# A change to a kernel

A Trainium2 kernel in raw Bass. Each change is traced through the code before it is run; then its result is given, and at the end why.

## The inputs

The reference program's inputs, by name, type and shape:

~~~text
x: float32 [4, 512, 256]
cond_256: float32 [4, 64]
L0_cond_Wqkv: float32 [768, 256]
L0_cond_bqkv: float32 [768]
L0_cond_Wout: float32 [256, 256]
L0_cond_bout: float32 [256]
L0_cond_Wc1: float32 [256, 320]
L0_cond_bc1: float32 [256]
L0_cond_Wc2: float32 [16, 256]
L0_cond_bc2: float32 [16]
L0_cond_We1: float32 [256, 64]
L0_cond_be1: float32 [256]
L0_cond_We2: float32 [256, 256]
L0_cond_be2: float32 [256]
L0_cond_ln_g: float32 [256]
L0_cond_ln_b: float32 [256]
L1_cond_q_right: float32 [4, 64]
L1_cond_spectral_gate: float32 [1, 1, 1, 64]
~~~

## The kernel

This version passes the check below. Parts that the changes do not touch are left out, as marked.

~~~python
from contextlib import ExitStack
import concourse.bass as bass
from concourse import mybir
ALU = mybir.AluOpType
ACT = mybir.ActivationFunctionType
AX_X = mybir.AxisListType.X
F32 = mybir.dt.float32
F32R = mybir.dt.float32r
P = 128
B, S, E = 4, 512, 256
H, HD, CD = 16, 16, 64
KT = E // P
IT = S // P
HG = 4
G = H // HG
GF = HG * HD
VW = 32
# ... lines 18 to 22 left out
MAX_ROW = TERMS * HD
HALF = P // 2
PAIRS = H // 2
K_LO, Q_LO = 0, 2
PER = G * IT * 2
# ... lines 28 to 31 left out
def pair_of(s):
    b, r = divmod(s, PER)
    return b, r // GS, s % IT, r % GS // IT
def step_of(b, g, j, pp):
# ... lines 36 to 43 stand in the diff
TWICE = tuple(s for s, n in enumerate(FIRST_TILES) if n == 2)
def smax_at(s):
    if s < len(FIRST_TILES):
        u = AHEAD + sum(FIRST_TILES[:s])
        return range(u, u + FIRST_TILES[s])
    return range(s + LEAD, min(s + LEAD + 1, STEPS))
# ... lines 50 to 95 stand in the diff
        k = job_bank(job)
# ... lines 97 to 109 stand in the diff
W64_E1, W64_C1, W64_COND, W64_QR, W64_GATE, W64_QUAT, W64_SIGN, W64_END = 0, 256, 512, 516, 520, 521, 553, 585
LEFT = [[(1, 0), (-1, 1), (-1, 2), (-1, 3)], [(1, 1), (1, 0), (-1, 3), (1, 2)],
        [(1, 2), (1, 3), (1, 0), (-1, 1)], [(1, 3), (-1, 2), (1, 1), (1, 0)]]
RIGHT = [[(1, 0), (1, 1), (1, 2), (1, 3)], [(-1, 1), (1, 0), (-1, 3), (1, 2)],
         [(-1, 2), (1, 3), (1, 0), (-1, 1)], [(-1, 3), (-1, 2), (1, 1), (1, 0)]]
# ... lines 115 to 129 stand in the diff
        wc2 = sb("wc2", [P, KT, VW])
        c64 = sb("c64", [CD, W64_END])
        row = sb("row", [P, ROW_END])
        frow = sb("frow", [B, FROW_END])
        col = sb("col", [P, COL_END])
        pe_tab = sb("pe_tab", [P, S])
# ... lines 136 to 143 stand in the diff
        stack = sb("stack", [P, 2, PAIRS, S], F32R)
        vals = sb("vals", [P, IT, H, VW])
        hT = sb("hT", [P, KT, S])
        zs = sb("zs", [P, P])
        ez = sb("ez", [P, IT, H])
        coh = sb("coh", [P, IT, H])
# ... lines 150 to 175 left out
        fexp = sb("fexp", [B, S])
        fpair = sb("fpair", [B, P])
# ... lines 178 to 184 stand in the diff
        def rows_of(b, n):
# ... lines 186 to 190 left out
        st_all = ctx.enter_context(nc.psum_tensor("st_ps", [P, 2, S], F32))
        o_ps = ctx.enter_context(nc.psum_tensor("o_ps", [P, S], F32))
        job_ps = [ctx.enter_context(nc.psum_tensor(f"job_ps{i}", [P, S], F32)) for i in range(2)] + [o_ps]
# ... lines 194 to 202 left out
        ld_col, ld_wqk, ld_wvc, ld_w64, ld_row = map(
            sem, ("ld_col", "ld_wqk", "ld_wvc", "ld_w64", "ld_row"))
        ld_frow = sem("ld_frow")
        ld_we2, ld_wc2, ld_ident, ld_pe, ld_wo = map(sem, ("ld_we2", "ld_wc2", "ld_ident", "ld_pe", "ld_wo"))
        ld_ones, ld_dbias = sem("ld_ones"), sem("ld_dbias")
        ld_wdir = [sem(f"ld_wdir{pp}") for pp in range(2)]
        ld_x, ld_tok = sem("ld_x"), sem("ld_tok")
# ... lines 210 to 215 stand in the diff
            sem, ("qk_f_done", "qk_hi_done", "qk_lo_done", "qk_written"))
        stack_loaded = [sem(f"stack_loaded{g}") for g in range(G)]
        ones_filled, warm_set = sem("ones_filled"), sem("warm_set")
        smax_filled, smax_reduced = sem("smax_filled"), sem("smax_reduced")
        max_rows_done, max_loaded = sem("max_rows_done"), sem("max_loaded")
        st_filled, exp_done, av_done, o_raw_done = map(sem, ("st_filled", "exp_done", "av_done", "o_raw_done"))
        v_new_done, v_ready, v_blank = sem("v_new_done"), sem("v_ready"), sem("v_blank")
        v_pairs_done, v_sum_done = sem("v_pairs_done"), sem("v_sum_done")
        h_ready, zs_done, ez_done, coh_done = map(sem, ("h_ready", "zs_done", "ez_done", "coh_done"))
        last_out_filled = sem("last_out_filled")
        norm_step, fvec_done, oT_ready = sem("norm_step"), sem("fvec_done"), sem("oT_ready")
        y_done, out_ready = sem("y_done"), sem("out_ready")
        out_stored = [sem(f"out_stored{n}") for n in range(2)]
        pool_step = sem("pool_step")
        map_spread, amap_done, wf_done = sem("map_spread"), sem("amap_done"), sem("wf_done")
        hE_done, fld_done, fpair_done, frecip_done = map(sem, ("hE_done", "fld_done", "fpair_done", "frecip_done"))
        fdev_done, fsq_done = sem("fdev_done"), sem("fsq_done")
        fpairT_done, fmax_done, fexp_done, fatt_done = map(
            sem, ("fpairT_done", "fmax_done", "fexp_done", "fatt_done"))
        fa_written, fa_loaded = sem("fa_written"), sem("fa_loaded")
        QK = ("q0", "k0", "q1", "k1")
        def read_out(job, b):
            n = int(job[-1]) if job[-1].isdigit() else 0
            if job in QK:
                return qk_f_done, 4 * b + QK.index(job) + 1
            for beside, r in with_maxima(b).items():
                if job == f"max{r}":
                    return {"z": zs_done, "zT": ez_done, "field": fvec_done}[beside], b + 1
            return {
                "v": (v_new_done, 2 * b + n + 1), "max": (max_rows_done, BP * b + n + 1),
                "coh": (h_ready, KT * b + n + 1), "z": (zs_done, b + 1),
                "tokens": (norm_step, 3 * (G * b + n) + 3), "back": (oT_ready, KT * b + n + 1),
                "out": (out_ready, IT * b + n + 1), "cond": (hE_done, 4), "field_pre": (fld_done, 1),
                "amap": (amap_done, n + 1), "field_pair": (fpairT_done, 1), "field_logits": (fexp_done, 1),
            }[job.rstrip("01234567")]
        def job_due(job, b, s):
            return JOB_AT.get((job, b)) == s
        def filled(eng, job, b):
            eng.wait_ge(job_filled[JOB_BANK[job, b]], filled_before((job, b)) + 1)
            return job_ps[JOB_BANK[job, b]]
        block = ctx.enter_context(nc.Block())
# ... lines 257 to 263 stand in the diff
            sp.wait_ge(ld_x_first[0], 16)
# ... lines 265 to 281 stand in the diff
            def write_hi(b, n, side):
                if b:
                    for g in (2 * n, 2 * n + 1):
                        wait(sp, stack_loaded[g], 32 * (b if g else b - 1))
# ... lines 286 to 294 left out
            def read_stack(b, g):
                wait(sp, st_filled, 2 * (PER * (b - 1) + GS * (g + 1)) if b else 0)
                sp.wait_ge(qk_written, 64 * (2 * b + g // 2 + 1))
                for a in range(2):
                    first = g % 2 * HG + 2 * a
                    src = scratch[g // 2].rearrange("a t (r h) s -> (t r) a h s", h=P // HD)
                    sp.dma_start(stack[a * HALF:a * HALF + MAX_ROW, :, 2 * g:2 * g + 2, :].bitcast(F32),
                                 src[:, :, first:first + 2, :]).then_inc(stack_loaded[g], 16)
            def load_maxima(p):
                sp.wait_ge(max_rows_done, p + 1)
                wait(sp, st_filled, 2 * IT * (p - BP + 1))
                for a in range(2):
                    at = a * HALF + MAX_ROW
                    sp.dma_start(stack[at:at + 1, 0, p % BP, :].bitcast(F32).rearrange("o (i p) -> o i p", p=P),
                                 max_rows[a * IT:(a + 1) * IT, :].bitcast(F32)).then_inc(max_loaded, 16)
            def load_field(b):
                wait(sp, oT_ready, KT * b)
                sp.dma_start(fa_now[:, :], fa_rows[b:b + 1].to_broadcast([P, S])).then_inc(fa_loaded, 16)
            def store(b, half):
                sp.wait_ge(out_ready, IT * b + 2 * half + 2)
# ... lines 315 to 320 stand in the diff
            load_maxima(0)
            sp.wait_ge(ld_ones, 16)
            for a in range(2):
                at = a * HALF + MAX_ROW
                sp.dma_start(stack[at:at + 1, 1, GP:PAIRS].bitcast(F32),
                             ones_copy.rearrange("o (n s) -> o n s", s=S)).then_inc(ones_filled, 16)
# ... lines 327 to 330 left out
            load_x(1)
            sp.dma_start(wc2[:, :, :], wc2T.rearrange("(k p) n -> p k n", p=P)).then_inc(ld_wc2, 16)
            load_maxima(1)
            read_stack(0, 2)
# ... lines 335 to 347 stand in the diff
            write_lo(1, 0, 1)
# ... lines 349 to 355 left out
            write_lo(1, 1, 1)
# ... lines 357 to 362 stand in the diff
            load_field(0)
            for b in range(1, B):
                more = b < B - 1
                load_maxima(BP * b + 1)
                read_stack(b, 3)
# ... lines 368 to 373 stand in the diff
                    write_hi(b + 1, 0, 1)
# ... lines 375 to 386 stand in the diff
                    write_hi(b + 1, 1, 1)
                    write_lo(b + 1, 1, 1)
                load_maxima(BP * b + 5)
                if more:
# ... lines 391 to 393 left out
                if more:
                    read_stack(b + 1, 2)
                store(b - 1, 0)
                if not more:
# ... lines 398 to 403 stand in the diff
                sp.wait_ge(out_stored[n], 16 * B)
        @block.gpsimd
        def _(pool):
            count = [0]
            def chain(ins):
                ins.then_inc(pool_step, 1)
                count[0] += 1
# ... lines 411 to 421 stand in the diff
                pool.wait_ge(qk_f_done, 4 * b + 2 * n + side + 1)
# ... lines 423 to 432 left out
            def sum_values(b):
                pool.wait_ge(v_new_done, 2 * (b + 1))
                wait(pool, fvec_done, b)
                nc.gpsimd.tensor_tensor(v_sum[:, :, :], v_new[:, 0:2], v_new[:, 2:4], ALU.add).then_inc(v_pairs_done, 1)
                pool.wait_ge(v_pairs_done, b + 1)
                nc.gpsimd.tensor_tensor(v_sum[:, 0], v_sum[:, 0], v_sum[:, 1], ALU.add).then_inc(v_sum_done, 1)
            def values(b, g):
                pool.wait_ge(v_new_done, 2 * (b + 1))
                wait(pool, av_done, IT * (G * (b - 1) + g + 1) if b else 0)
                src = v_new[:, :, g * GF:(g + 1) * GF].rearrange("p i (h d) -> p i h d", h=HG)
                part = vals[:, :, g * HG:(g + 1) * HG]
                nc.gpsimd.tensor_tensor(part[:, :, :, 0:HD], src, part[:, :, :, HD:HD + 1]
                                        .to_broadcast([P, IT, HG, HD]), ALU.mult).then_inc(v_ready, 1)
# ... lines 446 to 457 left out
            def y_product(b, k):
                if k == 0:
                    wait(pool, out_stored[b % 2], 32 * (b // 2))
                dst, a, s = y_parts(y[:, b % 2], tmp, x_tok[:, :, :], IT)[k]
                chain(nc.gpsimd.tensor_tensor(dst, a, s, ALU.mult))
            def y_sum(b, k):
                ins = nc.gpsimd.tensor_tensor(y[:, b % 2], y[:, b % 2], tmp, ALU.add)
                if k == 3:
                    ins.then_inc(y_done, 1)
                    pool.wait_ge(y_done, b + 1)
                else:
                    chain(ins)
            nc.gpsimd.memset(vals[:, :, :, :], 0.0).then_inc(v_blank, 1)
            chain(nc.gpsimd.memset(n_half[:, :], -0.5))
# ... lines 472 to 481 stand in the diff
            q_T = c64[:, W64_COND:W64_GATE].rearrange("d (n c) -> d n c", n=2)
# ... lines 483 to 544 left out
            pool.wait_ge(ld_row, 16)
            for b in range(B):
                more = b + 1 < B
                if b and more:
# ... lines 549 to 591 stand in the diff
            def qk_first(n, side):
                ps = filled(act, QK[2 * n + side], 0)
                m = COL_BQK + 2 * side + n
                nc.scalar.activation(rows_of(0, n)[1][:, side, :], ps[:, :], ACT.Identity,
                                     bias=col[:, m:m + 1]).then_inc(qk_hi_done, 1)
                qk_plain(0, n, side)
            def qk_plain(b, n, side):
                ps = filled(act, QK[2 * n + side], b)[:, :]
                if b:
                    act.wait_ge(qk_lo_done, 4 * b + 2 * n + side - 1)
                m = COL_BQK + 2 * side + n
                nc.scalar.activation(rows_of(b, n)[0][:, side, :], ps, ACT.Identity,
                                     bias=col[:, m:m + 1]).then_inc(qk_f_done, 1)
            def max_row(b, r):
# ... lines 606 to 611 left out
                wait(act, max_loaded, 32 * p)
                nc.scalar.activation(max_rows[:, :], ps[0:2 * IT, 0:P], ACT.Copy, scale=-1.0).then_inc(max_rows_done, 1)
# ... lines 614 to 654 left out
            def exponentials(s):
                act.wait_ge(st_filled, 2 * (s + 1))
                if s >= RING:
                    b, g, j, _ = pair_of(s - RING)
                    act.wait_ge(av_done, IT * (G * b + g) + j + 1)
# ... lines 660 to 669 left out
            def read_jobs(s):
                for b in range(B):
# ... lines 672 to 676 left out
                    if job_due("field_pair", b, s):
                        field_turned()
                    if job_due("field_logits", b, s):
# ... lines 680 to 707 stand in the diff
            direct_high(1, 1)
            qk_first(1, 0)
            qk_first(1, 1)
# ... lines 711 to 724 left out
        def _(dve):
# ... lines 726 to 731 left out
            def values(b, half):
                ps = filled(dve, f"v{half}", b)
                if half == 0:
                    wait(dve, v_ready, G * b)
                    wait(dve, v_sum_done, b)
                if b == 0:
                    dve.wait_ge(ld_row, 16)
                nc.vector.tensor_tensor(
                    v_new[:, 2 * half:2 * half + 2, :], ps[:, :].rearrange("p (i e) -> p i e", i=2),
                    row[:, ROW_BV:ROW_BV + E].unsqueeze(1).to_broadcast([P, 2, E]), ALU.add).then_inc(v_new_done, 1)
# ... lines 742 to 776 left out
            def reduce_scores(u):
                b, g, pp, i = smax_of(u)
                for a in range(2):
                    v = 2 * u + a
                    at = a * IT + i
# ... lines 782 to 792 left out
            def read_jobs(s):
                for b in range(B):
# ... lines 795 to 806 left out
                    for i in range(IT):
                        if job_due(f"out{i}", b, s):
                            output(b, i)
                    for half in range(2):
                        if job_due(f"v{half}", b, s):
# ... lines 812 to 818 stand in the diff
            direct_low(0, 1)
# ... lines 820 to 838 left out
        def _(pe):
            def claim(job, b):
                if JOB_BEFORE[job, b] is None:
                    wait(pe, dir_lo_done, 3 if JOB_BANK[job, b] == 2 else 0)
# ... lines 843 to 879 stand in the diff
                    pe.wait_ge(warm_set, 1)
                c0 = (2 * pp + side) * P
                nc.tensor.matmul(direct_bank(pp, side), dbias[:, c0:c0 + P], warm[:, :], start=True, stop=False)
            def direct(pp, side, k):
# ... lines 884 to 887 left out
                c0 = (2 * pp + side) * P
                ins = nc.tensor.matmul(direct_bank(pp, side), w_dir[:, k, c0:c0 + P], x_raw[:, k, :], start=False,
                                       stop=(k == KT - 1))
                if k == KT - 1:
                    ins.then_inc(dir_filled, 1)
            def coherence_rows(b, ps):
                pe.wait_ge(h_ready, KT * (b + 1))
                if b == 0:
                    pe.wait_ge(ld_wc2, 16)
                for k in range(KT):
                    for i in range(IT):
                        ins = nc.tensor.matmul(ps[i * VW:(i + 1) * VW, :], wc2[:, k, :], hT[:, k, i * P:(i + 1) * P],
# ... lines 900 to 904 left out
            def field_out(b, ps):
                pe.wait_ge(v_sum_done, b + 1)
                for blk in range(KT):
                    ins = nc.tensor.matmul(ps[:, blk:blk + 1], v_sum[:, 0, blk * P:(blk + 1) * P],
                                           vals[:, 0, 0, HD:HD + 1], start=True, stop=True)
                return ins
            def maxima_rows(b, r):
                p = BP * b + r
                if p == 0:
                    pe.wait_ge(dir_lo_done, 2)
                    pe.wait_ge(ld_ident, 16)
                    ps, done = st_all[:, 1], maxA_filled
                else:
                    ps, done = claim(f"max{r}", b)
                pe.wait_ge(smax_reduced, 2 * IT * (p + 1))
                ins = nc.tensor.transpose(ps[0:2 * IT, 0:P], maxima[:, p % 4, :], ident[:, :])
# ... lines 921 to 980 left out
            def field_turned():
                ps, done = claim("field_pair", 0)
                pe.wait_ge(fpair_done, 1)
                nc.tensor.transpose(ps[:, 0:B], fpair[:, :], ident[0:B, 0:B]).then_inc(done, 1)
            def field_logits():
                ps, done = claim("field_logits", 0)
# ... lines 987 to 989 left out
            def scores_for_max(u):
                b, g, pp, i = smax_of(u)
                if b == 0 and g == 0:
                    pe.wait_ge(dir_lo_done, 2 * (pp + 1))
                elif u % GS == 0:
                    pe.wait_ge(stack_loaded[g], 32 * (b + 1 if g else b))
                wait(pe, smax_reduced, 2 * u + 2 - SMAX)
                for a in range(2):
                    at = a * HALF
                    nc.tensor.matmul(smax_all[:, (2 * u + a) % SMAX], stack[at:at + MAX_ROW, 0, 2 * g + pp, i * P:(i + 1) * P],
                                     stack[at:at + MAX_ROW, 1, 2 * g + pp, :],
                                     start=True, stop=True).then_inc(smax_filled, 1)
            def scores(s):
# ... lines 1003 to 1007 left out
                wait(pe, exp_done, st_before(s) + 1)
# ... lines 1009 to 1013 left out
                for a in range(2):
                    at = a * HALF
# ... lines 1016 to 1018 left out
            def weigh_values(n):
                b, g, j = n // (G * IT), n // IT % G, n % IT
                pe.wait_ge(exp_done, step_of(b, g, j, 1) + 1)
                if j == 0:
                    if n == 0:
                        pe.wait_ge(v_blank, 2)
                        pe.wait_ge(*read_out("v1", 0))
                    pe.wait_ge(v_ready, G * b + g + 1)
                    wait(pe, norm_step, 3 * (G * b + g))
                for h in range(HG):
                    a, pp = divmod(h, 2)
                    ins = nc.tensor.matmul(o_ps[h * VW:(h + 1) * VW, :], vals[:, j, HG * g + h, :],
# ... lines 1031 to 1040 stand in the diff
                        if job_due(f"max{r}", b, s):
                            maxima_rows(b, r)
                for b in range(B):
                    for g in range(G):
                        if job_due(f"tokens{g}", b, s):
                            by_tokens(b, g)
                    for blk in range(KT):
                        if job_due(f"back{blk}", b, s):
                            by_features(b, blk)
                if job_due("z", 0, s):
# ... lines 1051 to 1058 stand in the diff
                for n in range(2):
                    if job_due(f"amap{n}", 0, s):
                        map_rows(n)
                if job_due("field_pair", 0, s):
                    field_turned()
                if job_due("field_logits", 0, s):
                    field_logits()
                for b in range(B):
# ... lines 1067 to 1089 stand in the diff
            pe.wait_ge(dir_lo_done, 1)
            direct_bias_rows(1, 1)
# ... lines 1092 to 1111 stand in the diff
                jobs(s)
                if s in LAST_OUT_STEPS:
                    last_output(LAST_OUT_STEPS[s], 0)
            weigh_values(B * G * IT - 1)
# ... lines 1116 to 1119 left out
def kernel(x, cond_256, L0_cond_Wqkv, L0_cond_bqkv, L0_cond_Wout, L0_cond_bout, L0_cond_Wc1, L0_cond_bc1,
# ... lines 1121 to 1137 left out
    w64 = np.concatenate([f(L0_cond_We1).T, f(L0_cond_Wc1)[:, E:].T, q_left.T, q_right.T,
                          f(L1_cond_spectral_gate).reshape(CD, 1), parts.reshape(CD, 32), signs.reshape(CD, 32)],
# ... lines 1140 to 1145 stand in the diff
        for half in range(2):
            for t in range(TERMS):
                for pp in range(2):
                    placed[pp, :, half, t * HD:(t + 1) * HD] = a[:, 2 * half + pp]
        return placed.reshape(2 * E, -1)
    direct_bias = direct(bqkv).reshape(2, 2, 2, HALF)
# ... lines 1152 to 1155 left out
    rows = np.concatenate([bqkv[2 * E:], f(L0_cond_bout)])[None, :]
    frows = np.concatenate([f(L0_cond_be2), f(L0_cond_ln_g), f(L0_cond_ln_b)])[None, :]
    bc2, wc2 = zeros(IT, VW), zeros(VW, E)
    bc2[:, :H], wc2[:H] = f(L0_cond_bc2), f(L0_cond_Wc2)
# ... lines 1160 to 1167 stand in the diff
    }
    arrays = {name: np.ascontiguousarray(a) for name, a in arrays.items()}
# ... lines 1170 to 1174 left out
~~~

## The check

Each version is built for the chip and then run in the instruction-level simulator with its race detector on. The run must end, and the outputs must be finite and agree with the reference within bounds. A version can fail by a data race, a semaphore race, a deadlock, NaN or inf, wrong values, a read of memory that it has not written, or a refusal by the build. The simulator fills memory that was never written with NaN and refuses most reads of bytes that still belong to an earlier tile. The race detector takes semaphore waits and drains, with what follows from them, as order. Queue order serves between TensorE's matmuls and transposes, except in the row-tile case below; on another engine it does not order a compute instruction's write after an earlier compute instruction's read, whatever the distance. It also counts as data races, when nothing orders them, two engines on one PSUM bank and 32-partition quadrant, reads included; two matmuls from different row tiles of one tiling mode into one bank and quadrant; and two Pool instructions in which different Q7 cores both read or both write the same 16 partitions, the cores being counted from each operand's start partition. A wait on an engine's compute instruction covers its earlier compute instructions. Most reads of SBUF or PSUM bytes last written under another tensor's name are refused, padding included.

## Change 1, to the kernel above

~~~diff
--- before.py
+++ after.py
@@ -36,8 +36,8 @@
     return PER * b + GS * g + IT * pp + j
 def av_step(n):
     return GS * (n // IT) + IT + 1 + n % IT
-AHEAD = 6
-FIRST_TILES = (2, 0, 1, 1, 2, 1, 1, 2, 1, 2)
+AHEAD = 4
+FIRST_TILES = (2, 2, 1, 1, 2, 1, 1, 2, 1, 2)
 LEAD = AHEAD + sum(FIRST_TILES) - len(FIRST_TILES)
 GP = 2
 BP = G * GP
@@ -50,46 +50,57 @@
 def smax_of(u):
     b, r = divmod(u, PER)
     return b, r // GS, r % GS // IT, r % IT
-JOB_STEP = {"q0": 1 - PER, "k0": 4 - PER, "q1": 9 - PER, "k1": 12 - PER, "v0": 17 - PER, "v1": 20 - PER,
-            "coh0": 25 - PER, "coh1": 28 - PER, **{f"max{r}": IT * r - 5 for r in range(BP)},
-            "tokens0": 11, "tokens1": 19, "tokens2": 27, "tokens3": PER + 3, "back0": 27, "back1": PER + 11,
-            "out0": PER + 18, "out1": PER + 26, "out2": PER + 34, "out3": PER + 42}
-JOB_STEP_OF = {0: {"q0": -4, "k0": -3, "q1": -2, "k1": -1, "cond": -1, "v0": 0, "max1": 1, "v1": 1, "coh0": 2,
-                   "coh1": 3, "max2": 5, "z": 5, "amap0": 6, "max3": 8, "amap1": 10, "field_pre": 13,
-                   "field_pair": 21, "field_logits": 24, "back0": 35},
-               1: {"q0": 9 - PER, "k0": 12 - PER, "q1": 17 - PER, "k1": 18 - PER, "v0": 20 - PER, "coh0": 25 - PER,
-                   "v1": 26 - PER, "coh1": 28 - PER},
-               B - 2: {"back1": PER + 9, "out0": PER + 12, "out1": PER + 17, "out2": PER + 18, "out3": PER + 20},
-               B - 1: {"back0": 22}}
-FIRST = ("v0", "v1", "coh0", "coh1")
-RANK = ["cond", *(f"max{r}" for r in range(BP)), "tokens0", "tokens1", "tokens2", "tokens3", "back0", "back1", "z",
-        "field_pre", "amap0", "amap1", "field_pair", "field_logits", "out0", "out1", "out2", "out3",
-        "q0", "k0", "q1", "k1", "v0", "v1", "coh0", "coh1"]
-BANK_OF = {("cond", 0): 2, ("k0", 0): 1, ("k1", 0): 1, ("v1", 0): 2, ("coh1", 0): 1,
-           ("z", 0): 1, ("field_pre", 0): 1, ("max3", 0): 0, ("amap1", 0): 1, ("field_pair", 0): 1, ("field_logits", 0): 1,
-           ("k1", 1): 1, ("v1", 1): 1, ("back1", B - 1): 0}
+SLOTS = 4
+FIRST_PRODUCTS = ([(0, c, s) for k in (0, 2) for c in (0, 1) for s in (k, k + 1)] + [(1, 0, s) for s in range(SLOTS)])
+PRODUCTS = ([(0, 0, s) for s in range(SLOTS)] + [(1, 0, s) for s in range(SLOTS)] + [(0, 1, s) for s in range(SLOTS)])
+PAIR_OF = {"qk0": ("q0", "k0"), "qk1": ("q1", "k1"), "coh": ("coh0", "coh1")}
+PAIR_STEP = {"qk0": 1 - PER, "qk1": 9 - PER, "coh": 25 - PER}
+PAIR_PARTS = (2, 5, 5)
+PAIR_STEP_OF = {0: {"qk0": -4, "qk1": -2, "coh": 2}, 1: {"qk0": 10 - PER, "qk1": 17 - PER, "coh": 25 - PER}}
+VALUE_STEPS = (17 - PER, 18 - PER, 19 - PER, 20 - PER)
+VALUE_STEPS_OF = {0: (0, 0, 1, 1), 1: (20 - PER, 22 - PER, 29 - PER, 30 - PER)}
+JOB_STEP = {**{f"max{r}": IT * r - 5 for r in range(BP)},
+            "tokens0": 9, "tokens1": 17, "tokens2": 25, "tokens3": PER + 1, "back0": 22, "back1": PER + 6,
+            "out0": PER + 12, "out1": PER + 20, "out2": PER + 28, "out3": PER + 36}
+JOB_STEP_OF = {0: {"cond": -1, "max1": 2, "max2": 5, "z": 5, "amap0": 6, "max3": 8, "amap1": 8, "field_pre": 15,
+                   "field_pair": 22, "field_logits": 31, "back0": PER + 5},
+               B - 2: {"back1": PER + 6, "out0": PER + 10, "out1": PER + 12, "out2": PER + 18, "out3": PER + 20}}
+RANK = ["q0", "k0", "q1", "k1", "coh0", "coh1", "cond", *(f"max{r}" for r in range(BP)),
+        "tokens0", "tokens1", "tokens2", "tokens3", "back0", "back1", "z",
+        "field_pre", "amap0", "amap1", "field_pair", "field_logits", "out0", "out1", "out2", "out3", "v0", "v1"]
+BANK_OF = {("v1", 0): 2, ("max1", 0): 2, ("max2", 0): 0, ("max3", 0): 0, ("z", 0): 1, ("amap0", 0): 0, ("amap1", 0): 1,
+           ("field_pair", 0): 1, ("v1", 1): 0}
 def with_maxima(b):
-    return {"zT": 3, "field": 6} if b == 0 else {"z": 2, "zT": 3, "field": 6}
+    return {"zT": 3, "field": 6} if b == 0 else {"z": 1, "zT": 2, "field": 6}
+def pair_parts(pair, b):
+    first = PER * b + PAIR_STEP_OF.get(b, PAIR_STEP)[pair]
+    sizes = PAIR_PARTS if b else {"coh": (6, 6)}.get(pair, (12,))
+    return {first + i: range(sum(sizes[:i]), sum(sizes[:i + 1])) for i in range(len(sizes))}
+def value_steps(b):
+    return [PER * b + t for t in VALUE_STEPS_OF.get(b, VALUE_STEPS)]
 def job_steps():
-    when = {}
+    when, first = {}, {}
     for b in range(B):
         for name, t in {**JOB_STEP, **JOB_STEP_OF.get(b, {})}.items():
             if not (b == 0 and name == "max0") and not (b == B - 1 and name.startswith("out")):
-                when[name, b] = PER * b + t
-    return when
-JOB_AT = job_steps()
+                when[name, b] = first[name, b] = PER * b + t
+        for pair, names in PAIR_OF.items():
+            steps = pair_parts(pair, b)
+            for name in names:
+                first[name, b], when[name, b] = min(steps), max(steps)
+        for half in range(2):
+            first[f"v{half}", b], when[f"v{half}", b] = value_steps(b)[2 * half:2 * half + 2]
+    return when, first
+JOB_AT, JOB_FROM = job_steps()
 def job_rank(job):
-    at = JOB_AT[job]
-    return at, at in TWICE and job[0] not in FIRST, RANK.index(job[0])
+    return JOB_FROM[job], job not in (("v0", 0), ("v1", 0)), RANK.index(job[0])
 JOB_ORDER = sorted(JOB_AT, key=job_rank)
 LAST_OUT = STEPS - GS + 1
 LAST_OUT_STEPS = {LAST_OUT + i: i for i in range(IT)}
 WIDE = STEPS - LEAD + 2
 def job_bank(job):
-    name = job[0].rstrip("01234567")
-    if name == "max":
-        return BANK_OF.get(job, int(job[0][-1]) % 2)
-    return BANK_OF.get(job, {"tokens": 2, "back": 1, "out": 1}.get(name, 0))
+    name, n = job[0].rstrip("01234567"), int(job[0][-1]) if job[0][-1].isdigit() else 0
+    return BANK_OF.get(job, {"k": 1, "coh": n, "v": n, "max": (2, 1)[n % 2], "tokens": 2, "out": 2, "cond": 2}.get(name, 0))
 def job_banks():
     bank, before, last = {}, {}, {0: None, 1: None, 2: None}
     for job in JOB_ORDER:
@@ -97,13 +108,14 @@
         bank[job], before[job], last[k] = k, last[k], job
     return bank, before, last[1]
 JOB_BANK, JOB_BEFORE, LAST_IN_1 = job_banks()
-X_HIGH = {3: [(1, 0)], 4: [(1, 1)], **{PER * (b - 2) + 14 + 4 * k: [(b, k)] for b in range(2, B) for k in range(KT)}}
+X_HIGH = {5: [(1, 0)], 6: [(1, 1)], **{PER * (b - 1) - 3 + k: [(b, k)] for b in range(2, B) for k in range(KT)}}
 def filled_before(job):
     return sum(JOB_BANK[other] == JOB_BANK[job] for other in JOB_ORDER[:JOB_ORDER.index(job)])
 def st_pair(s):
     return 1 if s >= WIDE and (s - WIDE) % 2 else 0
 def st_before(s):
     return s - 2 if s >= WIDE + 1 else s - 1
+W_QK, W_COH, W_V, W_END = 0, 1024, 1536, 2048
 ROW_BV, ROW_BOUT, ROW_END = 0, 256, 512
 FROW_BE2, FROW_LNG, FROW_LNB, FROW_END = 0, 256, 512, 768
 COL_BQK, COL_BC1, COL_BE1, COL_LOW, COL_BC2, COL_END = 0, 4, 6, 8, 10, 11
@@ -115,15 +127,15 @@
 def wait(eng, sem, value):
     if value > 0:
         eng.wait_ge(sem, value)
-def build(nc, x, xT, wqkvT, wc1T, wdirT, wc2T, we2T, woutT, w64, rows, frows, cols, pe_table, identity, ones, direct_bias, out):
+def build(nc, x, xT, w_all, wdirT, wc2T, we2T, woutT, w64, rows, frows, cols, pe_table, identity, ones, direct_bias, out):
     with ExitStack() as ctx:
         def sb(name, shape, dt=F32):
             return ctx.enter_context(nc.sbuf_tensor(name, shape, dt))
         def sem(name):
             return ctx.enter_context(nc.semaphore(name))
-        w_raw = sb("w_raw", [P, KT, 1024])
-        w_hi = sb("w_hi", [P, KT, 1024], F32R)
-        w_lo = sb("w_lo", [P, KT, 1024], F32R)
+        w_raw = sb("w_raw", [P, W_END])
+        w_hi = sb("w_hi", [P, W_END], F32R)
+        w_lo = sb("w_lo", [P, W_END], F32R)
         we2 = sb("we2", [P, KT, E])
         wo = sb("wo", [P, KT, E])
         wf = sb("wf", [P, KT, E])
@@ -136,8 +148,8 @@
         ident = sb("ident", [P, P])
         x_tok = sb("x_tok", [P, IT, E])
         x_raw = sb("x_raw", [P, KT, S])
-        x_hi = sb("x_hi", [P, 2, KT, S], F32R)
-        x_lo = sb("x_lo", [P, 2, KT, S], F32R)
+        x_hi = sb("x_hi", [P, SLOTS, S], F32R)
+        x_lo = sb("x_lo", [P, SLOTS, S], F32R)
         qk_f = sb("qk_f", [P, 2, S])
         qk_hi = sb("qk_hi", [P, 2, S], F32R)
         qk_lo = sb("qk_lo", [P, 2, S], F32R)
@@ -178,7 +190,7 @@
         fpairT = sb("fpairT", [P, B])
         fvec = sb("fvec", [P, KT])
         fa_now = pe_tab
-        oT = w_raw[:, :, :].rearrange("p k n -> p (k n)").rearrange("p (b k s) -> p b k s", b=2, k=KT)
+        oT = w_raw[:, :].rearrange("p (b k s) -> p b k s", b=2, k=KT)
         second_f, second_hi, second_lo = (t.rearrange("p i e -> p (i e)").rearrange("p (a s) -> p a s", a=2)
                                           for t in (o_tok[:, :, :], x_tok[:, :, :], y[:, 1]))
         second_hi, second_lo = second_hi.bitcast(F32R), second_lo.bitcast(F32R)
@@ -210,6 +222,7 @@
         ld_x_first = [sem(f"ld_x_first{k}") for k in range(KT)]
         maxA_filled = sem("maxA_filled")
         w_hi_done, w_lo_done, x_hi_done, x_lo_done = map(sem, ("w_hi_done", "w_lo_done", "x_hi_done", "x_lo_done"))
+        x_hi_turned, x_lo_turned = sem("x_hi_turned"), sem("x_lo_turned")
         dir_filled, dir_hi_done, dir_lo_done = map(sem, ("dir_filled", "dir_hi_done", "dir_lo_done"))
         job_filled = [sem(f"job_filled{i}") for i in range(3)]
         qk_f_done, qk_hi_done, qk_lo_done, qk_written = map(
@@ -257,7 +270,6 @@
         @block.sync
         def _(sp):
             wdir = wdirT.rearrange("(k p) n -> p k n", p=P)
-            qk_w = wqkvT.rearrange("(k p) n -> p k n", p=P)
             sp.dma_start(dbias[:, :], direct_bias).then_inc(ld_dbias, 16)
             sp.dma_start(w_dir[:, :, 0:E], wdir[:, :, 0:E]).then_inc(ld_wdir[0], 16)
             sp.dma_start(col[:, :], cols).then_inc(ld_col, 16)
@@ -265,17 +277,22 @@
             sp.dma_start(w_dir[:, :, E:2 * E], wdir[:, :, E:2 * E]).then_inc(ld_wdir[1], 16)
             sp.dma_start(ones_copy, ones).then_inc(ld_ones, 16)
             sp.dma_start(ident[:, :], identity).then_inc(ld_ident, 16)
-            sp.dma_start(w_raw[:, :, 2 * E:3 * E], qk_w[:, :, 2 * E:3 * E]).then_inc(ld_wvc, 16)
-            sp.dma_start(w_raw[:, :, 3 * E:4 * E],
-                         wc1T[0:E, :].rearrange("(k p) n -> p k n", p=P)).then_inc(ld_wvc, 16)
-            sp.dma_start(c64[:, :], w64).then_inc(ld_w64, 16)
-            sp.dma_start(row[:, :], rows.to_broadcast([P, ROW_END])).then_inc(ld_row, 16)
+            sp.dma_start(w_raw[:, W_COH:W_END], w_all[:, W_COH:W_END]).then_inc(ld_wvc, 16)
             def load_x(b):
                 wait(sp, x_lo_done, b)
                 if b == 1:
                     sp.wait_ge(dir_filled, 4)
                 sp.dma_start(x_raw[:, :, :],
                              xT.rearrange("(k p) (b s) -> b p k s", p=P, b=B)[b]).then_inc(ld_x, 16)
+            def turn_x(done, value, part, turned):
+                sp.wait_ge(done, value)
+                for a in range(2):
+                    sp.dma_start(part[a * HALF:(a + 1) * HALF, KT:SLOTS].bitcast(F32),
+                                 part[(1 - a) * HALF:(2 - a) * HALF, 0:KT].bitcast(F32)).then_inc(turned, 16)
+            def turn_x_hi(b):
+                turn_x(x_hi_done, 2 * b + 2, x_hi, x_hi_turned)
+            def turn_x_lo(b):
+                turn_x(x_lo_done, b + 1, x_lo, x_lo_turned)
             def load_tokens(b):
                 wait(sp, y_done, b)
                 sp.dma_start(x_tok[:, :, :], x.rearrange("b (i p) e -> b p i e", p=P)[b]).then_inc(ld_tok, 16)
@@ -315,6 +332,10 @@
                 dst = out.rearrange("b (i p) e -> b p i e", p=P)[b]
                 sp.dma_start(dst[:, 2 * half:2 * half + 2, :],
                              y[:, b % 2, 2 * half:2 * half + 2, :]).then_inc(out_stored[b % 2], 16)
+            turn_x_hi(0)
+            turn_x_lo(0)
+            sp.dma_start(c64[:, :], w64).then_inc(ld_w64, 16)
+            sp.dma_start(row[:, :], rows.to_broadcast([P, ROW_END])).then_inc(ld_row, 16)
             for side in range(2):
                 write_hi(0, 0, side)
                 write_lo(0, 0, side)
@@ -335,13 +356,15 @@
             sp.dma_start(we2[:, :, :], we2T.rearrange("(k p) n -> p k n", p=P)).then_inc(ld_we2, 16)
             sp.dma_start(frow[:, :], frows.to_broadcast([B, FROW_END])).then_inc(ld_frow, 16)
             load_maxima(2)
+            turn_x_hi(1)
+            turn_x_lo(1)
             read_stack(0, 3)
+            load_x(2)
             sp.dma_start(wo[:, :, :], woutT.rearrange("(k p) n -> p k n", p=P)).then_inc(ld_wo, 16)
             sp.dma_start(pe_tab[:, :], pe_table).then_inc(ld_pe, 16)
             load_maxima(3)
             load_tokens(0)
             load_maxima(4)
-            load_x(2)
             write_hi(1, 0, 0)
             write_lo(1, 0, 0)
             write_hi(1, 0, 1)
@@ -357,6 +380,8 @@
             load_maxima(7)
             read_stack(1, 2)
             load_maxima(8)
+            turn_x_hi(2)
+            turn_x_lo(2)
             sp.wait_ge(fatt_done, 1)
             sp.dma_start(fa_rows, fexp[:, :]).then_inc(fa_written, 16)
             sp.wait_ge(fa_written, 16)
@@ -368,6 +393,8 @@
                 if b + 2 < B:
                     load_x(b + 2)
                 load_maxima(BP * b + 2)
+                if b >= 2:
+                    store(b - 2, 1)
                 if more:
                     write_hi(b + 1, 0, 0)
                     write_lo(b + 1, 0, 0)
@@ -375,12 +402,10 @@
                     write_lo(b + 1, 0, 1)
                 load_maxima(BP * b + 3)
                 load_tokens(b)
+                load_field(b)
                 if more:
                     read_stack(b + 1, 0)
-                load_field(b)
                 load_maxima(BP * b + 4)
-                if b >= 2:
-                    store(b - 2, 1)
                 if more:
                     write_hi(b + 1, 1, 0)
                     write_lo(b + 1, 1, 0)
@@ -398,6 +423,9 @@
                     store(b - 1, 1)
                 else:
                     load_maxima(BP * b + 8)
+                if b + 2 < B:
+                    turn_x_hi(b + 2)
+                    turn_x_lo(b + 2)
             for half in range(2):
                 store(B - 1, half)
             for n in range(2):
@@ -411,11 +439,11 @@
                 pool.wait_ge(pool_step, count[0])
             def w_low(n, c0, c1):
                 pool.wait_ge(w_hi_done, n + 1)
-                nc.gpsimd.tensor_tensor(w_lo[:, :, c0:c1], w_raw[:, :, c0:c1], w_hi[:, :, c0:c1].bitcast(F32),
+                nc.gpsimd.tensor_tensor(w_lo[:, c0:c1], w_raw[:, c0:c1], w_hi[:, c0:c1].bitcast(F32),
                                         ALU.subtract).then_inc(w_lo_done, 1)
             def x_low(b):
                 pool.wait_ge(x_hi_done, 2 * b + 2)
-                nc.gpsimd.tensor_tensor(x_lo[:, b % 2], x_raw[:, :, :], x_hi[:, b % 2].bitcast(F32),
+                nc.gpsimd.tensor_tensor(x_lo[:, 0:KT], x_raw[:, :, :], x_hi[:, 0:KT].bitcast(F32),
                                         ALU.subtract).then_inc(x_lo_done, 1)
             def qk_high(b, n, side):
                 qk_f_of, qk_hi_of, _ = rows_of(b, n)
@@ -472,10 +500,10 @@
             chain(nc.gpsimd.memset(n_ones[:, :], 1.0))
             pool.wait_ge(v_blank, 1)
             nc.gpsimd.memset(vals[:, :, :, HD:HD + 1], 1.0).then_inc(v_blank, 1)
-            w_low(0, 0, 2 * E)
+            w_low(0, W_QK, W_COH)
             qk_low(0, 0, 0)
             qk_low(0, 0, 1)
-            w_low(1, 2 * E, 4 * E)
+            w_low(1, W_COH, W_END)
             qk_low(0, 1, 0)
             qk_low(0, 1, 1)
             pool.wait_ge(ld_w64, 16)
@@ -549,43 +577,46 @@
                     qk_split(b + 1, 0, 0)
                     qk_split(b + 1, 0, 1)
                 y_bias(b)
+                y_product(b, 0)
                 if b and more:
                     qk_split(b + 1, 1, 0)
                     qk_split(b + 1, 1, 1)
-                y_product(b, 0)
                 y_product(b, 1)
+                y_sum(b, 1)
+                if b:
+                    y_product(b, 2)
+                    y_sum(b, 2)
+                if more:
+                    values(b + 1, 0)
+                    values(b + 1, 1)
+                    sum_values(b + 1)
+                    values(b + 1, 2)
+                if b + 2 < B:
+                    x_low(b + 2)
                 if b == 0:
                     pool.wait_ge(frecip_done, 1)
                     nc.gpsimd.tensor_scalar(fexp[:, :], fexp[:, :], fstat[:, 7:8], FI, ALU.mult,
                                             ALU.mult).then_inc(fatt_done, 1)
-                y_sum(b, 1)
-                if b + 2 < B:
-                    x_low(b + 2)
-                y_product(b, 2)
-                y_sum(b, 2)
-                if more:
-                    values(b + 1, 0)
-                    values(b + 1, 1)
+                    y_product(b, 2)
+                    y_sum(b, 2)
                 y_product(b, 3)
                 y_sum(b, 3)
                 if more:
-                    values(b + 1, 2)
-                    sum_values(b + 1)
                     values(b + 1, 3)
         @block.scalar
         def _(act):
             def x_high(b):
                 for k in range(KT):
                     act.wait_ge(ld_x_first[k], 16)
-                nc.scalar.activation(x_hi[:, b % 2], x_raw[:, :, :], ACT.Copy).then_inc(x_hi_done, 2)
+                nc.scalar.activation(x_hi[:, 0:KT], x_raw[:, :, :], ACT.Copy).then_inc(x_hi_done, 2)
             def x_high_half(b, k):
                 act.wait_ge(ld_x, 16 * b)
-                wait(act, h_ready, KT * (b - 1))
-                wait(act, v_new_done, 2 * (b - 1))
-                nc.scalar.activation(x_hi[:, b % 2, k], x_raw[:, k], ACT.Copy).then_inc(x_hi_done, 1)
+                act.wait_ge(h_ready, KT * b)
+                act.wait_ge(v_new_done, 2 * b)
+                nc.scalar.activation(x_hi[:, k], x_raw[:, k], ACT.Copy).then_inc(x_hi_done, 1)
             def w_high(loaded, value, c0, c1):
                 act.wait_ge(loaded, value)
-                nc.scalar.activation(w_hi[:, :, c0:c1], w_raw[:, :, c0:c1], ACT.Copy).then_inc(w_hi_done, 1)
+                nc.scalar.activation(w_hi[:, c0:c1], w_raw[:, c0:c1], ACT.Copy).then_inc(w_hi_done, 1)
             def direct_high(pp, side):
                 act.wait_ge(dir_filled, 2 * pp + side + 1)
                 nc.scalar.activation(stack[:, side, pp, :], direct_bank(pp, side), ACT.Copy).then_inc(dir_hi_done, 1)
@@ -680,28 +711,24 @@
                         field_exp()
                     for n in range(2):
                         for side in range(2):
-                            if job_due(QK[2 * n + side], b, s):
-                                if b:
-                                    qk_plain(b, n, side)
-                                else:
-                                    qk_first(n, side)
+                            if b and job_due(QK[2 * n + side], b, s - side):
+                                qk_plain(b, n, side)
                     for blk in range(KT):
-                        if job_due(f"coh{blk}", b, s):
+                        if job_due(f"coh{blk}", b, s - blk):
                             coherence_hidden(b, blk)
             for k in range(KT):
                 act.dma_start(x_raw[:, k, :], xT.rearrange("(k p) (b s) -> b k p s", p=P, b=B)[0, k]
                               ).then_inc(ld_x_first[k], 16)
-            act.dma_start(w_raw[:, :, 0:2 * E], wqkvT.rearrange("(k p) n -> p k n", p=P)[:, :, 0:2 * E]
-                          ).then_inc(ld_wqk, 16)
+            act.dma_start(w_raw[:, W_QK:W_COH], w_all[:, W_QK:W_COH]).then_inc(ld_wqk, 16)
             act.wait_ge(warm_set, 1)
             nc.scalar.activation(zs[0:1, 0:1], warm[:, 0:1], ACT.Exp)
             x_high(0)
             direct_high(0, 0)
-            w_high(ld_wqk, 16, 0, 2 * E)
+            w_high(ld_wqk, 16, W_QK, W_COH)
             act.wait_ge(ld_col, 16)
             direct_high(0, 1)
             qk_first(0, 0)
-            w_high(ld_wvc, 32, 2 * E, 4 * E)
+            w_high(ld_wvc, 16, W_COH, W_END)
             qk_first(0, 1)
             direct_high(1, 0)
             max_row(0, 0)
@@ -812,7 +839,7 @@
                             values(b, half)
             nc.vector.memset(warm[:, :], 1.0).then_inc(warm_set, 1)
             dve.wait_ge(x_hi_done, 2)
-            nc.vector.tensor_tensor(x_lo[:, 0], x_raw[:, :, :], x_hi[:, 0].bitcast(F32),
+            nc.vector.tensor_tensor(x_lo[:, 0:KT], x_raw[:, :, :], x_hi[:, 0:KT].bitcast(F32),
                                     ALU.subtract).then_inc(x_lo_done, 1)
             dve.wait_ge(ld_col, 16)
             direct_low(0, 0)
@@ -843,37 +870,46 @@
                 else:
                     pe.wait_ge(*read_out(*JOB_BEFORE[job, b]))
                 return job_ps[JOB_BANK[job, b]], job_filled[JOB_BANK[job, b]]
-            def split_product(out_ap, stat, mov, part):
-                for n in part:
-                    k, a, c = ((0, 0, 0), (1, 0, 0), (0, 0, 1), (1, 0, 1), (0, 1, 0), (1, 1, 0))[n]
-                    ins = nc.tensor.matmul(out_ap, stat(a, k), mov(c, k), start=(n == 0), stop=(n == 3 * KT - 1))
-                return ins
             w = (w_hi, w_lo)
             xs = (x_hi, x_lo)
-            def project(job, b, part=range(3 * KT)):
+            def project_pair(pair, b, part):
+                c0, width = {"qk0": (W_QK, 2 * P), "qk1": (W_QK + P, 2 * P), "coh": (W_COH, P)}[pair]
+                names = PAIR_OF[pair]
                 if part[0] == 0:
-                    claim(job, b)
-                k = JOB_BANK[job, b]
-                ps, done = job_ps[k], job_filled[k]
-                kind, n = job[:-1], int(job[-1])
-                pe.wait_ge(x_hi_done, 2 * b + 2)
-                pe.wait_ge(x_lo_done, b + 1)
-                if b == 0:
-                    pe.wait_ge(w_hi_done, 1 if kind in "qk" else 2)
-                    if part[-1] >= 2 * KT:
-                        pe.wait_ge(w_lo_done, 1 if kind in "qk" else 2)
-                if kind == "v":
-                    for tile in range(2):
-                        i = 2 * n + tile
-                        ins = split_product(ps[:, tile * E:(tile + 1) * E],
-                                            lambda a, k: xs[a][:, b % 2, k, i * P:(i + 1) * P],
-                                            lambda c, k: w[c][:, k, 2 * E:3 * E], part)
-                else:
-                    c0 = {"q": 0, "k": E, "coh": 3 * E}[kind] + n * P
-                    ins = split_product(ps[:, :], lambda a, k: w[a][:, k, c0:c0 + P],
-                                        lambda c, k: xs[c][:, b % 2, k, :], part)
-                if part[-1] == 3 * KT - 1:
-                    ins.then_inc(done, 1)
+                    claim(names[0], b)
+                    claim(names[1], b)
+                for m in part:
+                    a, c, s = (PRODUCTS if b else FIRST_PRODUCTS)[m]
+                    if pair == "qk0":
+                        if c:
+                            pe.wait_ge(x_lo_turned if s >= KT else x_lo_done, 32 * (b + 1) if s >= KT else b + 1)
+                        else:
+                            pe.wait_ge(x_hi_turned if s >= KT else x_hi_done, 32 * (b + 1) if s >= KT else 2 * b + 2)
+                    if b == 0 and m == part[0]:
+                        pe.wait_ge(w_hi_done, 2 if pair == "coh" else 1)
+                    if b == 0 and a:
+                        pe.wait_ge(w_lo_done, 2 if pair == "coh" else 1)
+                    at = c0 + s * width
+                    for half, name in enumerate(names):
+                        rows_at = half * HALF
+                        ins = nc.tensor.matmul(job_ps[half][:, :], w[a][rows_at:rows_at + HALF, at:at + P],
+                                               xs[c][rows_at:rows_at + HALF, s, :], start=(m == 0),
+                                               stop=(m == len(PRODUCTS) - 1))
+                        if m == len(PRODUCTS) - 1:
+                            ins.then_inc(job_filled[half], 1)
+            def project_values(b, i):
+                half, tile = divmod(i, 2)
+                if tile == 0:
+                    claim(f"v{half}", b)
+                    if b == 0:
+                        pe.wait_ge(w_lo_done, 2)
+                ps = job_ps[JOB_BANK[f"v{half}", b]]
+                for n, (a, c, k) in enumerate([(0, 0, 0), (0, 0, 1), (0, 1, 0), (0, 1, 1), (1, 0, 0), (1, 0, 1)]):
+                    at = W_V + k * E
+                    ins = nc.tensor.matmul(ps[:, tile * E:(tile + 1) * E], xs[c][:, k, i * P:(i + 1) * P],
+                                           w[a][:, at:at + E], start=(n == 0), stop=(n == 3 * KT - 1))
+                if tile == 1:
+                    ins.then_inc(job_filled[JOB_BANK[f"v{half}", b]], 1)
             def direct_bias_rows(pp, side):
                 if pp == side == 0:
                     pe.wait_ge(ld_dbias, 16)
@@ -1031,10 +1067,17 @@
                                            probs[:, step_of(b, g, j, pp) % RING, a, :], start=(j == 0),
                                            stop=(j == IT - 1))
                 ins.then_inc(av_done, 1)
-            def first_jobs(s):
-                for job in ("v0", "v1", "coh0", "coh1"):
-                    if job_due(job, 0, s):
-                        project(job, 0)
+            def pair_jobs(s):
+                for b in range(B):
+                    for pair in PAIR_OF:
+                        part = pair_parts(pair, b).get(s)
+                        if part and s >= 0:
+                            project_pair(pair, b, part)
+            def value_jobs(s, first):
+                for b in range(1) if first else range(1, B):
+                    for i in range(IT):
+                        if value_steps(b)[i] == s:
+                            project_values(b, i)
             def small_jobs(s):
                 for b in range(B):
                     for r in range(BP):
@@ -1051,8 +1094,6 @@
                     ps, done = claim("z", 0)
                     coherence_rows(0, ps[:, 0:P]).then_inc(done, 1)
             def jobs(s):
-                if s not in TWICE:
-                    first_jobs(s)
                 small_jobs(s)
                 if job_due("field_pre", 0, s):
                     field_rows()
@@ -1067,23 +1108,20 @@
                     for i in range(IT):
                         if job_due(f"out{i}", b, s):
                             output(b, i)
-                for b in range(1, B):
-                    for job in QK + ("v0", "v1", "coh0", "coh1"):
-                        if job_due(job, b, s):
-                            project(job, b)
+                value_jobs(s, False)
             direct_bias_rows(0, 0)
             direct_bias_rows(0, 1)
             direct(0, 0, 0)
             direct(0, 0, 1)
             direct(0, 1, 0)
             direct(0, 1, 1)
-            project("q0", 0, range(2 * KT))
+            project_pair("qk0", 0, range(0, 4))
             direct_bias_rows(1, 0)
             scores_for_max(0)
             direct(1, 0, 0)
-            project("q0", 0, range(2 * KT, 3 * KT))
+            project_pair("qk0", 0, range(4, 8))
             scores_for_max(1)
-            project("k0", 0)
+            project_pair("qk0", 0, range(8, 12))
             scores_for_max(2)
             direct(1, 0, 1)
             scores_for_max(3)
@@ -1092,20 +1130,17 @@
             direct(1, 1, 0)
             maxima_rows(0, 0)
             direct(1, 1, 1)
+            project_pair("qk1", 0, range(12))
             conditions()
-            project("q1", 0)
-            scores_for_max(4)
-            project("k1", 0)
-            scores_for_max(5)
             for s in range(STEPS):
                 scores(s)
-                if s in TWICE:
-                    scores_for_max(smax_at(s)[0])
-                    first_jobs(s)
-                    scores_for_max(smax_at(s)[1])
-                else:
-                    for u in smax_at(s):
-                        scores_for_max(u)
+                tiles = smax_at(s)
+                for u in tiles[:1]:
+                    scores_for_max(u)
+                pair_jobs(s)
+                value_jobs(s, True)
+                for u in tiles[1:]:
+                    scores_for_max(u)
                 for n in range(B * G * IT):
                     if av_step(n) == s:
                         weigh_values(n)
@@ -1140,6 +1175,12 @@
                          axis=1)
     by_part = lambda a: a.reshape(4, P // HD, HD, -1).transpose(0, 2, 1, 3).reshape(2 * E, -1)
     wqkv, bqkv = f(L0_cond_Wqkv), f(L0_cond_bqkv)
+    def paired(first, second):
+        place = lambda a, order: a.reshape(-1, SLOTS, HALF)[:, order].transpose(2, 1, 0).reshape(HALF, -1)
+        return np.concatenate([place(first, [0, 2, 1, 3]), place(second, [1, 3, 0, 2])])
+    wqk, wc1 = by_part(wqkv[:2 * E]), f(L0_cond_Wc1)[:, :E]
+    w_all = np.concatenate([paired(wqk[:E], wqk[E:]), paired(wc1[:P], wc1[P:]),
+                            wqkv[2 * E:].T.reshape(KT, P, E).transpose(1, 0, 2).reshape(P, -1)], axis=1)
     def direct(a):
         a = a[:2 * E].reshape(2, H, HD, -1)
         placed = zeros(2, 2, 2, HALF, a.shape[-1])
@@ -1160,8 +1201,7 @@
     cols = np.concatenate([by_part(bqkv[:2 * E]).reshape(4, P), f(L0_cond_bc1).reshape(2, P),
                            f(L0_cond_be1).reshape(2, P), low, bc2.reshape(1, P)]).T
     arrays = {
-        "x": f(x), "xT": f(x).reshape(B * S, E).T,
-        "wqkvT": np.concatenate([by_part(wqkv[:2 * E]), wqkv[2 * E:]]).T, "wc1T": f(L0_cond_Wc1).T,
+        "x": f(x), "xT": f(x).reshape(B * S, E).T, "w_all": w_all,
         "wdirT": direct(wqkv).T, "wc2T": wc2.T, "we2T": f(L0_cond_We2).T, "woutT": f(L0_cond_Wout).T, "w64": w64,
         "rows": rows, "frows": frows, "cols": cols, "pe_table": table, "identity": np.eye(P, dtype=np.float32),
         "ones": np.ones((1, (PAIRS - GP) * S), np.float32), "direct_bias": direct_bias.reshape(1, 2 * E),
~~~

### Trace

1. Hunks in order.
- AHEAD 6→4, and FIRST_TILES gains two tiles at step 1.
- The job tables are rewritten. q/k and coh become pairs spread over steps, `out` and the even maxima (but for batch 0's `max2`) move to bank 2, `back` moves to bank 0.
- X_HIGH steps move, and W_* offsets are added.
- w_raw, w_hi and w_lo become flat [128, 2048]. x_hi and x_lo become four slots, single-buffered.
- Semaphores x_hi_turned and x_lo_turned, and the turning DMAs, are added.
- SP order changes for c64, row, load_x(2), load_field and store(b-2,1).
- Pool reorders products, values and x_low. ACT reads the second of each pair one step later.
- PE gets project_pair and project_values. The host packs w_all.

2. Tile counts. FIRST_TILES sums to 15, so LEAD = 4+15-10 = 9, as before (6+13-10). Step 0 gives tiles 4 and 5, step 1 gives 6 and 7, step 9 gives 17 and 18, step 10 gives 19 = 10+9. PE issues tiles 0 to 3 by hand, so the sequence has no gap. The DVE prologue is left out; whether it counts with AHEAD is not printed.

3. Weight layout. Does a turned slot meet the right weights? Slot 0 holds features 0-127 and slot 1 holds 128-255. The DMA puts features 64-127 in rows 0-63 of slot 2 and 192-255 in slot 3. The upper rows therefore hold 64-feature chunks 0,2,1,3 and the lower rows 1,3,0,2. `paired` uses exactly `[0, 2, 1, 3]` and `[1, 3, 0, 2]`. The qk width is 256×4 = 1024, coh is 128×4 = 512, v is 2×256; the end is 2048. `at = c0 + s * width` agrees. Both product lists hold 12 entries, `start=(m == 0)` and stop at 11. Values are right.

4. Row tiles. The K=64 matmuls start at partitions 0 and 64 for both operands, and write `job_ps[half]`, two different banks. Each accumulation stays in one row tile. Between the two halves of a pair, the PSUM rule on row tiles in one bank is not touched. `job_bank` gives q 0, k 1, coh0 0 and coh1 1, and no BANK_OF entry overrides them, so the hard-coded `job_filled[half]` agrees with JOB_BANK.

5. Can another job enter bank 0 or 1 during a spread pair? For b=1, qk0 takes steps 10-12, qk1 17-19 and coh 25-27. The maxima inside them are at 11, 19 and 27: max4, max6 and max0, all in bank 2. v0 takes 20 and 22 in bank 0, field_pair at 22 is in bank 1, and v1 takes 29 and 30. For b=2, qk0 is at 33-35 (max2 at 35), qk1 at 41-43 (max4 at 43), v at 49-52 and coh at 57-59 (max0 at 59). back0 of batch 0 is at 37, back1 at 38, back0 of batch 1 at 54. None falls inside. JOB_FROM ordering matches issue order, RANK putting values last except in batch 0.

6. The single-buffered x. x_high_half(b) overwrites slots 0-1 after `h_ready, KT * b` and `v_new_done, 2 * b`, which imply that batch b-1's coh and v matmuls ended, and PE's in-order matmuls before them. The turning DMAs that read those slots ended too, since PE waited 32*b. x_low and turn_x follow x_hi_done. x_raw reload waits x_lo_done, which follows x_hi_done. Each turn waits its full 32 per batch, as the Trainium skill's DMA page asks of a completion count. Every overwrite is ordered.

7. Does the wait deadlock? X_HIGH for (2,0) is at 32-3 = 29, while v1 of batch 1 ends at PE step 30. ACT at 29 waits for v_new_done 4. PE step 30 needs exp_done 30, that is exp(29), and weigh_values at 30 needs step_of 29, also 30. If ACT runs exp(29) before its x_high call, PE reaches v1 and the wait ends. In the opposite order it would be a cycle. The ACT loop is left out, so this stays a risk. For b=1, steps 5 and 6 follow coh1's read at 4; for b=3, 61 and 62 follow 60.

8. SP and Pool order. turn_x_lo(2) needs x_low(2), which follows values(1,2) with av_done 12 (step 24), sum_values(1) with v_new_done 4 and fvec_done 1 (step 19). PE needs the turned slots at 34. load_maxima(9) stands behind fatt_done, from field_logits at 31, and is needed at 36. store(0,1) waits out3 at 68, while write_hi(3,0) follows q0 at 67. No cycle shows. turn_x_hi(1) waits steps 5-6, ahead of read_stack(0,3), which is needed for tile 24 at step 15.

9. Bank 2 is shared with weigh_values, whose groups run at 8m+5 to 8m+8. tokens are at 8m+9; even maxima fall at 11, 19, 27, 35 and every 8 steps on, up to 115; `out` falls at 44, 52, 60 and 68, and for batch 2 at 106, 108, 114 and 116. All lie in the gaps, so no open sum is cleared.

10. Is the read finished before the next group's first write? weigh_values waits only exp_done, v_ready and `norm_step, 3 * (G * b + g)`. For maxima read by ACT, exp_done covers them: max at 43, exp at 44. For out0 at 44 the next write is at 45. PE's tile 54 at step 45 waits smax_reduced 2*54+2-SMAX. Five printed banks leave three, so SMAX is likely 3 and the wait is 107, the first half of tile 53, reduced by DVE in step 44. This covers output(44) if DVE calls read_jobs(44) before that reduction, and not if it calls it after. The DVE loop is left out. A field read at 19 against 21 is covered either way. The last such case, 116 against 117, still has tiles (up to step 118), so the cover, if present, holds throughout.

11. Aliases and space. oT views w_raw, 2048 words = 2·2·512, written only from back0 on, long after w_low. The x and w buffers keep or lower their size: x_hi is 4×512 as before. New DMAs are SBUF to SBUF with bitcasts on both sides, so there is no cast, legal on SP.

12. Weighing. Layout, banks, spreading and buffer reuse all close. Two places depend on left-out loops: out's read in bank 2 one step before weigh_values, and x_high at 29. Every bank-2 job was placed inside the gaps, and batch 2's outs end while tiles still carry order, which fits a schedule where the cover exists. The forecast is a narrow pass. The riskiest new access is weigh_values' write after `output`, closed only through the smax_reduced wait; failing that, it would be a bank race.

Verdict before the run: it passes the check (chance of passing: 56 in 100).

### Result

The version failed with a data race.

~~~text
PsumBankConflict: PSUM bank conflict (core 0): DVE READ(o_ps) and the earlier PE WRITE(o_ps) both use PSUM bank 5, partitions 0-31, and nothing orders them: the earlier instruction is PE instruction #609 and engine DVE is only synchronized with PE instructions through #604.
Prior Instruction I-3040 :  PE Matmult wait:S[norm_step]>=15 out=[dt.float32@o_ps_set:[[512, 32], [1, 512]]] in=[dt.float32@probs_set+4096:[[6144, 128], [1, 512]], dt.float32@vals_set+128:[[2048, 128], [1, 32]]] start_tensor_calc=True stop_tensor_calc=False tile_size=(128, 32) tile_position=(0, 0) 
Current Instruction I-1685 : DVE TensorTensor wait:S[y_done]>=1 out=[dt.float32@y_set:[[2048, 128], [1, 256]]] in=[dt.float32@o_ps_set:[[512, 128], [1, 256]], dt.float32@y_set:[[2048, 128], [1, 256]]] op=AluOpType.add  update:S[out_ready]++1
~~~

## Trying a fix

Step 10 found this. PE #609 waits norm_step>=15, so it is weigh_values(20), step 45; the DVE add into y is out0 of batch 0, filled at 44. The claim guards no weigh_values write. PE must wait out_ready for every earlier out job at each group.

~~~diff
--- before.py
+++ after.py
@@ -1062,4 +1062,5 @@
                     pe.wait_ge(v_ready, G * b + g + 1)
                     wait(pe, norm_step, 3 * (G * b + g))
+                    wait(pe, out_ready, sum(job[0].startswith("out") and at < av_step(n) for job, at in JOB_AT.items()))
                 for h in range(HG):
                     a, pp = divmod(h, 2)
~~~

At steps 45 to 69 the count rises from 1 to 4, and at 109 and 117 it is 10 and 12, so each group starts after the reads of all outs before it. Those reads need only earlier PE work and y_done; Pool reaches the latter on steps well before, so no cycle shows. Maxima stay ordered by exp_done. The remaining risk is a fault later than step 45 that the stopped run hid, in loops left out. Chance of passing: 70 in 100.

The patched version passed the check.

The pass confirms that the `out_ready` waits close the race and bring no deadlock; the patched version was not run on a chip. It cures the fault and keeps `out` in bank 2. That Pool raises `y_done` in time rested partly on left-out lines. Asking `read_out` for the bank's last earlier job would also cover maxima and the field.

## Why change 1 failed

The deciding rule is in the check and on the Trainium skill's PSUM page: two engines on one bank and quadrant need an order, a read against a write included. In the passing kernel `out` defaulted to bank 1, which `weigh_values` does not write, and `claim` ordered the jobs there. On a chip the matmul could overwrite the product before it is read, or collide with error 1004 and wrong reads. The harm depends on timing; not run.

The trace in hindsight. Step 10 had the exact place, then let it go on two unprinted things: "SMAX is likely 3" and the place of DVE's `read_jobs`. Its wait of 107 covers only DVE work before the second half of tile 53 is reduced, and PE issues tile 53 before out0's matmuls in step 44. The printed waits of `weigh_values` do not name `out_ready`, and its `norm_step` wait there is met by the read of a job at step 41. That should have been the finding.

Step 12 then argued that placement in the gaps "fits a schedule where the cover exists". Placement fixes PE's issue order and says nothing about DVE's completion.

Step 9's list omits batch 1's outs at 76, 84, 92 and 100, each one step before a group.

The possible cycle of step 7 is ruled out in the check: the patched version keeps `X_HIGH`.

To carry over. When jobs move to another PSUM bank, list every writer of that bank that does not go through the common claim, and find, for each of its writes, what orders it after the last read of the job before it: a wait on that reader, or on something that itself follows the read. A free step between the issues is no such order.
